# A change to a kernel

A Trainium2 kernel in raw Bass. Each change is traced through the code before it is run; then its result is given, and at the end why.

## The inputs

From the reference program:

~~~python
kernel_name = 'mk_decoder_postln_d2_seqx_r8_03e50f'
~~~

The reference program's inputs, by name, type and shape:

~~~text
x: float32 [128, 64, 128]
ctx_1024: float32 [128, 64, 128]
mask_Bx1xS2_if1: int32 [128, 1, 64]
L0_attn_Wq: float32 [128, 128]
L0_attn_Wk: float32 [128, 128]
L0_attn_Wv: float32 [256, 128]
L0_attn_Wg: float32 [256, 128]
L0_attn_Wgk1: float32 [32, 128]
L0_attn_Wgk2: float32 [128, 32]
L0_attn_bgk2: float32 [128]
L0_attn_Wout: float32 [128, 256]
L0_attn_rms_w: float32 [64]
L0_xattn_Wq: float32 [128, 128]
L0_xattn_bq: float32 [128]
L0_xattn_Wk: float32 [128, 128]
L0_xattn_bk: float32 [128]
L0_xattn_Wo: float32 [128, 128]
L0_xattn_bo: float32 [128]
L0_ffn_w_gate: float32 [512, 128]
L0_ffn_w_up: float32 [512, 128]
L0_ffn_w_down: float32 [128, 512]
L1_attn_W_attn: float32 [128, 384]
L1_attn_b_attn: float32 [384]
L1_attn_W_proj: float32 [128, 128]
L1_attn_b_proj: float32 [128]
L1_attn_temperature: float32 [1]
L1_xattn_Wq: float32 [128, 128]
L1_xattn_Wk: float32 [128, 128]
L1_xattn_Wv: float32 [128, 128]
L1_xattn_Wo: float32 [128, 128]
L1_ffn_base_w: float32 [128, 128]
L1_ffn_base_b: float32 [128]
L1_ffn_lora_A: float32 [128, 8]
L1_ffn_lora_B: float32 [8, 8, 128]
L1_ffn_router_w: float32 [8, 128]
L1_ffn_router_b: float32 [8]
~~~

## The kernel

This version passes the check below. Parts that the changes do not touch are left out, as marked.

~~~python
from contextlib import ExitStack
import numpy as np
import concourse.bass as bass
from concourse import mybir
SUBLAYERS = 6
NSEQ, SEQ, D = 128, 64, 128
P = 128
TILE = 2 * SEQ
NT = NSEQ * SEQ // TILE
G = 4
NG = NT // G
GW = G * TILE
H, HD = 16, 8
OH = H // 2
QH = H // 4
GH, GDK, GDV = 4, 32, 64
LEVELS = 6
HALF = SEQ // 2
DECAYS = (2 * LEVELS - 1) * HALF
NODES = LEVELS * HALF + HALF
INNER = 512
E, R = 8, 8
# ... lines 23 to 38 left out
def constants():
# ... lines 40 to 43 left out
    for level in range(LEVELS):
        up, low, m = level_tokens(level)
# ... lines 46 to 58 left out
    for half in range(2):
        for e in range(2):
            at = (2 * e + half) * HD
# ... lines 62 to 108 left out
        before = slotted[i - 1] if i else None
        after = slotted[i + 1] if i + 1 < len(slotted) else mix
# ... lines 111 to 127 left out
    before = slotted[-1]
# ... lines 129 to 132 left out
class Counts:
# ... lines 134 to 152 left out
    def await_nth(self, eng, name, g, n, per):
        self.wait(eng, name, g * per + n)
# ... lines 155 to 157 left out
    def free_group(self, eng, name, g, per, turn=2):
        if not (isinstance(g, int) and g < turn):
            self.wait(eng, name, (g - turn) * per + per)
# ... lines 161 to 181 left out
    b.stats = sb("stats", [P, 2, G, 6], F32)
# ... lines 183 to 188 left out
def vector_residual(nc, eng, sh, b, c, g, p, t, out_ps):
    c.await_tile(eng, "out_done", g, t)
# ... lines 191 to 195 left out
    nc.vector.bn_stats(b.stats[:, p, t, :], b.h[:, p, t, :]).then_inc(c["stats"], 1)
# ... lines 197 to 199 left out
def pool_variance(nc, eng, sh, b, c, g, p):
    st = b.stats[:, p, :, :]
    half = D // 2
    c.await_tile(eng, "stats", g, G - 1)
# ... lines 204 to 221 left out
def scalar_normalise(nc, eng, sh, b, c, g, p, t):
    c.await_nth(eng, "rstd", g, NORM_OPS, NORM_OPS)
    nc.scalar.activation(tokens(sh, g, t, 1), b.h[:, p, t, :], ACT.Identity,
                         bias=b.nshift[:, p, t:t + 1], scale=b.rstd[:, p, t:t + 1]).then_inc(c["norm"], 1)
def quads(S):
    return S[:, :].rearrange("q (r n) -> q r n", n=512)[:, :, 0:QH * SEQ].rearrange("q r (j k) -> q r j k", k=SEQ)
def tensor_scores(nc, S, still, spread, start=True, stop=True):
# ... lines 229 to 252 left out
def attention_over_keys(nc, sh, ac, am, prev):
    with ExitStack() as ctx:
# ... lines 255 to 277 left out
        kT, qT = sb("kT", [P, 2, GW]), sb("qT", [P, 2, GW])
# ... lines 279 to 290 left out
        S = bank("S", 4)
# ... lines 292 to 326 left out
        def _(pool):
# ... lines 328 to 330 left out
            def early(g, p, part):
# ... lines 332 to 335 left out
                if part == (3 if causal else 1):
                    c.await_nth(pool, "kT", g, 1, 1)
# ... lines 338 to 349 left out
        def _(pe):
# ... lines 351 to 367 left out
            def turn_x(g, p):
# ... lines 369 to 373 left out
                else:
                    c.await_nth(pe, "kT", g, 1, 1)
# ... lines 376 to 380 left out
            def early(g, p, part):
# ... lines 382 to 389 left out
                if part == 4:
                    c.await_nth(pe, "kT" if causal else "xT", g, 1, 1)
# ... lines 392 to 461 left out
            def output(g, p, t):
                c.await_tile(pe, "oT", g, t)
                nc.tensor.matmul(OB[t % 2][:, 2 * P:2 * P + D], oT[:, t % 2, :], wo[0 if g < NG else 1][:, :], start=True, stop=True) \
                    .then_inc(c["out_done"], 1)
# ... lines 466 to 479 left out
        def _(act):
            def keys(g, p):
                c.await_nth(act, "k_done", g, 1, 1)
                c.free_group(act, "spread", g, QH)
                nc.scalar.activation(kT[:, p, :], E_[:, :], ACT.Identity, bias=bk[:, 0:1] if g < NG else 0.0) \
                    .then_inc(c["kT"], 1)
# ... lines 486 to 489 left out
            def early(g, p, part):
# ... lines 491 to 498 left out
                if part == 4:
                    c.await_nth(act, "q_done", g, 1, 1)
                    c.free_tile(act, "scores", g, G - 1)
                    nc.scalar.activation(qT[:, p, :], E_[:, :], ACT.Identity, bias=bq[:, 0:1] if causal else 0.0,
                                         scale=qscale[0 if causal else 1][:, 0:1]).then_inc(c["qT"], 1)
# ... lines 504 to 521 left out
            def second(g, p, t):
                if n := back(g, p, t, 1, 2 * NG):
                    take(*n, 1)
                if n := back(g, p, t, 0, 2 * NG):
# ... lines 526 to 530 left out
                    nc.scalar.activation(pexp[:, tt % 2, :], pe_in[:, tt % 2, :], ACT.Exp).then_inc(c["exp"], 1)
# ... lines 532 to 580 left out
def attention_over_queries(nc, sh, a, prev):
    with ExitStack() as ctx:
# ... lines 583 to 606 left out
        kT, qT = sb("kT", [P, 2, GW]), sb("qT", [P, 2, GW])
        vtok = sb("vtok", [P, 2, G, D])
        spread[0] = sb("spread0", [P, G, 2, QH, SEQ])
        S = bank("S", 4)
# ... lines 611 to 625 left out
        c.last = {**{n: ("exp", NT) for n in range(4)}, 4: ("v", NG), 5: ("oT", NT), 6: ("oT", NT), 7: ("h", NT)}
        stage.normed = lambda eng, g: eng.wait_ge(c["norm"], (g + 1) * G)
        @stage.on("sync")
        def _(sp):
            for g in range(NG):
                c.free_group(sp, "k_done", g, 1)
# ... lines 632 to 683 left out
        def _(pe):
            def project(w, src, name):
                nc.tensor.matmul(E_[:, :], w[:, :], src, start=True, stop=True).then_inc(c[name], 1)
            def early(g, p, part):
# ... lines 688 to 691 left out
                if part == 0:
                    c.free_group(pe, "v", g, 1, turn=1)
# ... lines 694 to 701 left out
                if part == 3:
                    c.await_nth(pe, "qT", g, 1, 1)
                    pe.wait_ge(c[f"ctx{p}"], (g - p) * 8 + 16)
                    project(wk, cT[:, p, :], "k_done")
                if part == 5:
                    c.await_nth(pe, "kT", g, 1, 1)
                    for t in range(G):
                        last = nc.tensor.transpose(E_[:, t * TILE:(t + 1) * TILE], kT[:, p, t * TILE:(t + 1) * TILE],
                                                   sh.ident[:, :])
                    last.then_inc(c["v_done"], 1)
            def scores(g, p, t):
                if g == 0 and t == 0:
                    prev.c.freed(pe, 0, 1, 2, 3)
                if t == 0:
                    c.await_nth(pe, "spread", g, QH, QH)
                    c.await_nth(pe, "kT", g, 1, 1)
                c.free_last(pe, "sub", g, t, 1)
                c.free_last(pe, "direct", g, t, 1)
                tensor_scores(nc, S, kT[:, p, t * TILE:(t + 1) * TILE], spread[p][:, t, :, :, :]) \
# ... lines 721 to 735 left out
            def output(g, p, t):
# ... lines 737 to 740 left out
                nc.tensor.matmul(OUT[:, t * D:(t + 1) * D], oT[:, t % 2, :, :].rearrange("q s k -> q (s k)"), wo[:, :],
                                 start=True, stop=True).then_inc(c["out_done"], 1)
# ... lines 743 to 752 left out
        def _(act):
            def early(g, p, part):
                if g == 0 and part == 0:
                    act.wait_ge(c["prep"], PREP)
                if part == 0:
                    c.await_nth(act, "xT_done", g, 1, 1)
                    c.free_group(act, "q_done", g, 1)
                    nc.scalar.activation(b.xT[:, p, :], E_[:, :], ACT.Copy).then_inc(c["xT"], 1)
                if part == 1:
                    c.await_nth(act, "q_done", g, 1, 1)
                    c.free_group(act, "spread", g, QH)
                    nc.scalar.activation(qT[:, p, :], E_[:, :], ACT.Identity, bias=bq[:, 0:1], scale=qscale[:, 0:1]) \
                        .then_inc(c["qT"], 1)
                if part == 3:
                    c.await_nth(act, "k_done", g, 1, 1)
                    c.free_tile(act, "scores", g, G - 1)
                    c.free_group(act, "v_done", g, 1)
                    nc.scalar.activation(kT[:, p, :], E_[:, :], ACT.Identity, bias=bk[:, 0:1]).then_inc(c["kT"], 1)
# ... lines 771 to 775 left out
            def first(g, p, t):
                if n := back(g, p, t, 3):
                    gg, _, tt = n
                    c.await_tile(act, "pv", gg, tt)
                    c.free_last(act, "out_done", gg, tt, 2)
# ... lines 781 to 783 left out
            def second(g, p, t):
                if n := back(g, p, t, 0):
# ... lines 786 to 790 left out
                    for r in range(LEFT, 4):
                        for j in range(QH):
                            h = QH * r + j
                            last = nc.scalar.activation(pexp[:, tt, h * SEQ:(h + 1) * SEQ], quads(S)[:, r, j, :], ACT.Exp,
                                                        bias=least[:, tt % 2, h:h + 1], scale=-1.0,
# ... lines 796 to 798 left out
                    nc.scalar.activation(pexp[:, tt, :].rearrange("q (r j k) -> q r j k", r=4, j=QH)[:, 0:LEFT, :, :],
                                         pe_in[:, tt % 2, :, :, :], ACT.Exp, scale=-1.0).then_inc(c["exp"], 1)
# ... lines 801 to 845 left out
def gated_linear_attention(nc, sh, a):
    with ExitStack() as ctx:
# ... lines 848 to 852 left out
        VW = GH * GDV
        wq, wk = sb("wq", [P, D]), sb("wk", [P, D])
        wvg = sb("wvg", [P, 2 * VW])
# ... lines 856 to 858 left out
        bias, ones = sb("bias", [3, G, D], BF16), sb("ones", [3, P], BF16)
# ... lines 860 to 862 left out
        kT = sb("kT", [P, 2, GW])
        za, ze, zl = (sb(n, [P, GW]) for n in ("za", "ze", "zl"))
        g_ = sb("g_", [P, 2, GW])
        vg = sb("vg", [P, 2, G, 2 * VW])
        ex = sb("ex", [P, 2 * G, DECAYS])
        up = sb("up", [P, LEVELS - 1, 2 * G, HALF])
        low = sb("low", [P, LEVELS - 1, GW])
        node = sb("node", [P, NODES], I32)
        sh.early_end = nc.sbuf_base
        at = sb("at", [P, 2, GH, 2, SEQ])
        gate = sb("gate", [P, 2, G, VW])
        o = sb("o", [P, 2, G, VW])
        sq = sb("sq", [P, 2, 2, VW])
        ss = sb("ss", [P, 2, G * GH])
        sse, lns, r0, r1, r2, r3, rs = (sb(n, [P, G * GH]) for n in ("sse", "lns", "r0", "r1", "r2", "r3", "rs"))
        y = sb("y", [P, 2, 2, VW])
        yg = sb("yg", [P, 2, 2, VW])
        yT = sb("yT", [P, 2, 2, VW])
# ... lines 881 to 883 left out
        b.stats, b.mv = sb("stats", [P, 2, G, 6]), sb("mv", [P, 2, G, 2])
        b.ve, b.rstd, b.shift, b.nshift = (sb(n, [P, 2, G]) for n in ("ve", "rstd", "shift", "nshift"))
        sh.first_end = nc.sbuf_base
        sh.second_end = sh.first_end + 3 * INNER * 4
        GP = bank("GP", GH)
        E2 = bank("E", 2)
        EA, EB = E2[:, 0:512], E2[:, 512:1024]
        OB, OUT = bank("OB"), bank("OUT")
        gram_blocks = GP[:, :].rearrange("q (b w) -> q b w", w=256)
# ... lines 893 to 899 stand in the diff
        ZEROS = 4
        loads = [(wg1[:, :], a["Wgk1"]), (wg2[:, :], a["Wgk2_T"]),
                 (b3[:, :], a["bgk2"].rearrange("(a n) -> a n", a=1).to_broadcast([3, D])),
                 (wq[:, :], a["Wq_T"]), (wk[:, :], a["Wk_T"]), (wvg[:, 0:VW], a["Wv_T"]), (wvg[:, VW:], a["Wg_T"]),
                 (wout[:, :, :], a["Wout_T"].rearrange("(f q) n -> q f n", f=2)),
                 (rms[0:GDV, :], a["rms_w"].rearrange("(q a) -> q a", a=1)),
                 (rms[GDV:P, :], a["rms_w"].rearrange("(q a) -> q a", a=1)),
                 (decay[:, :], sh.dram["decay_sums"]), (node[:, :], sh.dram["node_mask"])]
# ... lines 908 to 924 left out
        def await_pair(eng, name, g, i, n, per):
            eng.wait_ge(c[name], g * 2 * per + i * per + n)
        stage = Stage(sh, c, loads)
        c.last = {**{n: ("at", 2 * NG * AT) for n in range(GH)}, 4: ("ex", NG * G), 5: ("yT", 2 * NG),
# ... lines 929 to 931 left out
        def _(pool):
            nc.gpsimd.memset(at[:, :, :, :, :], 0.0).then_inc(c["zeros"], 1)
            nc.gpsimd.memset(ones[:, :], 1.0).then_inc(c["zeros"], 1)
            pool.wait_ge(c["zeros"], 2)
            nc.gpsimd.memset(low[:, :, :], 0.0).then_inc(c["zeros"], 1)
# ... lines 937 to 939 left out
            def keys_and_fine(g, p, i):
                c.await_nth(pool, "ex", g, 2 * i + 2, G)
                c.await_nth(pool, "kT", g, 1, 1)
                free_pair(pool, "gram", g, i, 1, 1)
                seqs = slice(4 * i, 4 * i + 4)
                for level in range(LEVELS - 1):
                    nc.gpsimd.tensor_tensor(
                        halves(low[:, level, i * 256:(i + 1) * 256].rearrange("q (s k) -> q s k", k=SEQ), level, False),
                        nodes(ex[:, seqs, level * SEQ + HALF:(level + 1) * SEQ], level),
                        halves(kT[:, p, i * 256:(i + 1) * 256].rearrange("q (s k) -> q s k", k=SEQ), level, False),
                        ALU.mult).then_inc(c["low"], 1)
                level = LEVELS - 2
                nc.gpsimd.tensor_tensor(nodes(up[:, level, seqs, :], level),
                                        nodes(ex[:, seqs, level * SEQ:level * SEQ + HALF], level),
                                        halves(qu[:, p, seqs, 0:SEQ], level, True), ALU.mult).then_inc(c["fine"], 1)
                free_pair(pool, "gram", g, i, 1, 2)
                nc.gpsimd.tensor_tensor(qu[:, p, seqs, SEQ:],
                                        ex[:, seqs, DECAYS - HALF:],
                                        qu[:, p, seqs, 1:SEQ:2], ALU.mult).then_inc(c["fine"], 1)
            def squares(g, p, i):
                await_pair(pool, "o", g, i, 1, 1)
# ... lines 961 to 969 stand in the diff
            def norm_scales(g, p):
                c.await_nth(pool, "moments", g, G, G)
                c.free_group(pool, "norm", g, G)
                nc.gpsimd.tensor_scalar(b.ve[:, p, :], b.mv[:, p, :, 1], 1.0, LN_EPS, ALU.mult, ALU.add) \
                    .then_inc(c["rstd"], 1)
                c.await_nth(pool, "rstd", g, 1, 4)
                nc.gpsimd.tensor_tensor(b.rstd[:, p, :], b.ve[:, p, :], sh.neg_half[:, :], ALU.pow) \
# ... lines 977 to 983 left out
            def body(g, p, ahead):
# ... lines 985 to 987 left out
                if live(g):
                    keys_and_fine(g, p, 1)
                if l:
                    gated(g - 1, 1 - p, 1)
                if k:
                    norm_scales(g - 2, p)
                ahead(0)
# ... lines 995 to 1000 stand in the diff
                ahead(3)
                if n:
                    keys_and_fine(g + 1, 1 - p, 0)
            def drain(n):
                if n == 0:
                    norm_scales(NG - 2, 0)
                if n == 1:
# ... lines 1008 to 1013 left out
        def _(pe):
# ... lines 1015 to 1021 left out
            def turn_x(g, p):
                sh.arrived(pe, g)
                if g >= 1:
                    c.await_nth(pe, "ex", g - 1, G, G)
# ... lines 1026 to 1029 left out
            def gate_logits(g, p):
                c.await_nth(pe, "xT", g, 1, 1)
                nc.tensor.matmul(EA[:, :], ones[:, :], bias[:, :, :].rearrange("q t n -> q (t n)"), start=True, stop=False)
# ... lines 1033 to 1040 left out
            def keys(g, p):
                c.await_nth(pe, "qT", g, 1, 1)
                nc.tensor.matmul(EB[:, :], wk[:, :], b.xT[:, p, :], start=True, stop=True).then_inc(c["k_done"], 1)
            def values_and_gates(g, p, t, bank_):
                nc.tensor.matmul(bank_[:, :], b.xT[:, p, t * TILE:(t + 1) * TILE], wvg[:, :],
                                 start=True, stop=True).then_inc(c["vg_done"], 1)
            def decay_sums(g, p, t):
# ... lines 1048 to 1051 left out
                last.then_inc(c["ex_done"], 1)
            def gram(g, p, i):
                free_back(pe, "at", g, i, AT, 1)
                for level in range(LEVELS):
                    if level < LEVELS - 2:
                        await_pair(pe, "up", g, i, level + 1, UP)
                    else:
                        await_pair(pe, "fine", g, i, level - (LEVELS - 2) + 1, FINE)
                    if level < LEVELS - 1:
                        await_pair(pe, "low", g, i, level + 1, LOW)
                    for t in range(2):
                        for s_ in range(2):
                            for h in range(GH):
# ... lines 1065 to 1067 left out
                                if level < LEVELS - 1:
                                    last = nc.tensor.matmul(GP[s_ * SEQ:(s_ + 1) * SEQ, col:col + HALF],
                                                            low[rows, level, key], up[rows, level, seq, :],
                                                            start=True, stop=True)
                                else:
                                    last = nc.tensor.matmul(GP[s_ * SEQ:(s_ + 1) * SEQ, col:col + SEQ + HALF],
                                                            kT[rows, p, key], qu[rows, p, seq, :],
                                                            start=True, stop=True)
                last.then_inc(c["gram"], 1)
            def mix(g, p, i):
                await_pair(pe, "at", g, i, AT, AT)
                free_back(pe, "o", g, i, 1, 1)
                for t in range(2):
                    for h in range(GH):
                        for s_ in range(2):
                            rows = slice(s_ * SEQ, (s_ + 1) * SEQ)
                            last = nc.tensor.matmul(OB[rows, t * VW + h * GDV:t * VW + (h + 1) * GDV],
                                                    at[rows, i, h, t, :], vg[rows, p, 2 * i + t, h * GDV:(h + 1) * GDV],
                                                    start=True, stop=True)
                last.then_inc(c["o_done"], 1)
            def turn(g, i, bank_):
                await_pair(pe, "yg", g, i, 1, 1)
                for t in range(2):
                    for f in range(2):
                        last = nc.tensor.transpose(bank_[:, t * VW + f * P:t * VW + (f + 1) * P],
                                                   yg[:, i, t, f * P:(f + 1) * P], sh.ident[:, :])
                last.then_inc(c["yT_done"], 1)
            def output(g, i):
                await_pair(pe, "yT", g, i, 1, 1)
# ... lines 1097 to 1101 left out
                last.then_inc(c["out_done"], 1)
            def body(g, p, ahead):
# ... lines 1104 to 1106 left out
                if m:
                    c.await_nth(pe, "ex", g, 3, G)
# ... lines 1109 to 1113 left out
                if l:
                    if m:
                        c.await_nth(pe, "ex", g, G, G)
# ... lines 1117 to 1120 left out
                if n:
                    if l:
                        await_pair(pe, "yT", g - 1, 0, 1, 1)
                    queries(g + 1, 1 - p)
                if m:
                    c.await_nth(pe, "vg", g, G, G)
# ... lines 1127 to 1130 left out
                if m:
                    gram(g, p, 1)
                ahead(2)
                if n:
# ... lines 1135 to 1137 left out
                    c.await_nth(pe, "kT", g + 1, 1, 1)
                    values_and_gates(g + 1, 1 - p, 1, EB)
                    c.await_nth(pe, "vg", g + 1, 1, G)
                if l:
                    if not n:
                        await_pair(pe, "yT", g - 1, 0, 1, 1)
                    turn(g - 1, 1, EA if n else EB)
                ahead(3)
                if n:
                    if m:
                        await_pair(pe, "o", g, 0, 1, 1)
                    values_and_gates(g + 1, 1 - p, 2, OB)
                    c.await_nth(pe, "vg", g + 1, 2, G)
                    if l:
                        await_pair(pe, "yT", g - 1, 1, 1, 1)
                    decay_sums(g + 1, 1 - p, 0)
                if m:
                    if n:
                        c.await_nth(pe, "vg", g + 1, 3, G)
                    mix(g, p, 1)
                if n:
                    c.await_nth(pe, "ex", g + 1, 1, G)
                    decay_sums(g + 1, 1 - p, 1)
                    if m:
                        await_pair(pe, "o", g, 1, 1, 1)
                    else:
                        c.await_nth(pe, "vg", g + 1, 3, G)
                    values_and_gates(g + 1, 1 - p, 3, OB)
                    c.await_nth(pe, "ex", g + 1, 2, G)
                    decay_sums(g + 1, 1 - p, 2)
                    gram(g + 1, 1 - p, 0)
            def drain(n):
# ... lines 1170 to 1172 left out
                if n == 1:
                    await_pair(pe, "yT", NG - 2, 1, 1, 1)
                    turn(NG - 1, 0, EB)
                    await_pair(pe, "o", NG - 1, 1, 1, 1)
# ... lines 1177 to 1182 left out
        def _(act):
            nc.scalar.preload_act_table_set("natural_log_exp_and_others")
# ... lines 1185 to 1187 left out
            def inputs(g, p):
                c.await_nth(act, "xT_done", g, 1, 1)
                c.free_group(act, "vg_done", g, G)
                nc.scalar.activation(b.xT[:, p, :], EA[:, :], ACT.Copy).then_inc(c["xT"], 1)
            def softplus(g):
                c.await_nth(act, "z_done", g, 1, 1)
                c.free_group(act, "g", g, 1, turn=1)
                nc.scalar.activation(za[:, :], EA[:, :], ACT.Abs).then_inc(c["za"], 1)
            def softplus_rest(g):
                c.await_nth(act, "za", g, 1, 1)
                nc.scalar.activation(ze[:, :], za[:, :], ACT.Exp, scale=-1.0).then_inc(c["ze"], 1)
                c.await_nth(act, "ze", g, 1, 1)
                nc.scalar.activation(zl[:, :], ze[:, :], ACT.Ln, bias=1.0).then_inc(c["zl"], 1)
            def queries(g, p):
                c.await_nth(act, "q_done", g, 1, 1)
                c.free_group(act, "gram", g, 2)
                nc.scalar.activation(qu[:, p, :, 0:SEQ], EB[:, :].rearrange("q (s k) -> q s k", k=SEQ), ACT.Copy) \
# ... lines 1205 to 1219 stand in the diff
                    free_pair(act, "up", g, t // 2, UP, 1)
                    free_pair(act, "low", g, t // 2, LOW, 1)
                    free_pair(act, "fine", g, t // 2, FINE, 1)
                nc.scalar.activation(ex[:, 2 * t:2 * t + 2, :],
                                     E2[:, :].rearrange("q (s n) -> q s n", n=512)[:, :, 0:DECAYS], ACT.Exp) \
                    .then_inc(c["ex"], 1)
            def cross(g, i):
                await_pair(act, "gram", g, i, 1, 1)
                free_back(act, "o_done", g, i, 1, 2)
                for s_ in range(2):
                    rows = slice(s_ * SEQ, s_ * SEQ + HALF)
                    last = nc.scalar.activation(at[rows, i, :, :, HALF:].rearrange("q h t k -> q (h t) k"),
                                                gram_blocks[rows, :, 0:HALF], ACT.Copy)
                last.then_inc(c["cross"], 1)
            def outputs(g, p, i):
                await_pair(act, "o_done", g, i, 1, 1)
                if i == 0:
                    c.free_group(act, "y", g, 2)
                nc.scalar.activation(o[:, p, 2 * i:2 * i + 2, :], OB[:, :].rearrange("q (t n) -> q t n", n=VW), ACT.Copy) \
                    .then_inc(c["o"], 1)
            def inverse_roots(g):
                c.await_nth(act, "r", g, 1, R)
                nc.scalar.activation(lns[:, :], sse[:, :], ACT.Ln).then_inc(c["r_ln"], 1)
                c.await_nth(act, "r_ln", g, 1, 1)
                nc.scalar.activation(r0[:, :], lns[:, :], ACT.Exp, scale=-0.5).then_inc(c["r_exp"], 1)
            def turned(g, i, bank_):
                await_pair(act, "yT_done", g, i, 1, 1)
                free_pair(act, "out_done", g, i, 1, 1)
                nc.scalar.activation(yT[:, i, :, :], bank_[:, :].rearrange("q (t n) -> q t n", n=VW), ACT.Copy) \
                    .then_inc(c["yT"], 1)
            def normalise(g, p, t):
                c.await_nth(act, "rstd", g, 4, 4)
                nc.scalar.activation(tokens(sh, g, t, 1), b.h[:, p, t, :], ACT.Identity,
                                     bias=b.nshift[:, p, t:t + 1], scale=b.rstd[:, p, t:t + 1]).then_inc(c["norm"], 1)
            def body(g, p, ahead):
                m, n, l, k = live(g), live(g + 1), live(g - 1), live(g - 2)
# ... lines 1256 to 1263 stand in the diff
                    turned(g - 1, 0, EB)
                ahead(0)
                if n:
                    softplus(g + 1)
                    queries(g + 1, 1 - p)
                    softplus_rest(g + 1)
                if m:
# ... lines 1271 to 1277 stand in the diff
                    values_and_gates(g + 1, 1 - p, 0, EA)
                    values_and_gates(g + 1, 1 - p, 1, EB)
                if l:
                    turned(g - 1, 1, EA if n else EB)
                ahead(3)
                if n:
                    values_and_gates(g + 1, 1 - p, 2, OB)
                if k:
# ... lines 1286 to 1314 left out
        def _(dve):
# ... lines 1316 to 1336 left out
            nc.vector.tensor_copy(bias[:, :, :], b3[:, :].unsqueeze(1).to_broadcast([3, G, D])).then_inc(c["split"], 1)
            dve.wait_ge(c["zeros"], ZEROS)
            def log_decay(g, p):
                c.await_nth(dve, "zl", g, 1, 1)
                c.free_group(dve, "ex_done", g, G)
                nc.vector.scalar_tensor_tensor(g_[:, p, :], EA[:, :], 0.0, zl[:, :], ALU.min, ALU.subtract) \
                    .then_inc(c["g"], 1)
            def keys(g, p):
                c.await_nth(dve, "k_done", g, 1, 1)
                c.free_group(dve, "gram", g, 2)
                nc.vector.tensor_copy(kT[:, p, :], EB[:, :]).then_inc(c["kT"], 1)
            def upper(g, p, i):
                c.await_nth(dve, "ex", g, 2 * i + 2, G)
                c.await_nth(dve, "qT", g, 1, 1)
                free_pair(dve, "gram", g, i, 1, 1)
                seqs = slice(4 * i, 4 * i + 4)
                for level in range(LEVELS - 2):
                    nc.vector.tensor_tensor(nodes(up[:, level, seqs, :], level),
                                            nodes(ex[:, seqs, level * SEQ:level * SEQ + HALF], level),
                                            halves(qu[:, p, seqs, 0:SEQ], level, True), ALU.mult).then_inc(c["up"], 1)
            def place(g, p, i):
                await_pair(dve, "cross", g, i, 1, 1)
                blocks = at[:, i, :, :, :].rearrange("q h t k -> q (h t) k")
                n = 0
                for level in range(1, LEVELS - 1):
                    m, pieces = span(level)
                    if level > 1:
                        await_pair(dve, "at", g, i, n, AT)
                    nc.vector.copy_predicated(
# ... lines 1366 to 1368 left out
                        nodes(gram_blocks[:, :, level * HALF:(level + 1) * HALF], level)).then_inc(c["at"], 1)
                    n += 1
                base = (LEVELS - 2) * HALF
                await_pair(dve, "at", g, i, n, AT)
                nc.vector.copy_predicated(blocks, node[:, base:base + SEQ].unsqueeze(1).to_broadcast([P, 2 * GH, SEQ]),
                                          gram_blocks[:, :, (LEVELS - 1) * HALF:(LEVELS - 1) * HALF + SEQ]) \
                    .then_inc(c["at"], 1)
                await_pair(dve, "at", g, i, n + 1, AT)
                nc.vector.copy_predicated(blocks[:, :, 1:SEQ:2],
                                          node[:, base + SEQ:].unsqueeze(1).to_broadcast([P, 2 * GH, HALF]),
                                          gram_blocks[:, :, (LEVELS - 1) * HALF + SEQ:]).then_inc(c["at"], 1)
            def sum_squares(g, p, i):
                await_pair(dve, "sq", g, i, 1, 1)
# ... lines 1382 to 1384 left out
            def mean_square(g, p):
                c.await_nth(dve, "ss", g, 2, 2)
                c.free_group(dve, "r", g, R, turn=1)
                nc.vector.tensor_scalar(sse[:, :], ss[:, p, :], 1.0 / GDV, LN_EPS, ALU.mult, ALU.add).then_inc(c["r"], 1)
            def refine_roots(g):
# ... lines 1390 to 1396 left out
                c.free_group(dve, "y", g, 2, turn=1)
                nc.vector.tensor_tensor(rs[:, :], r3[:, :], r0[:, :], ALU.mult).then_inc(c["r"], 1)
            def scaled(g, p, i):
                c.await_nth(dve, "r", g, R, R)
                free_pair(dve, "yg", g, i, 1, 1)
# ... lines 1402 to 1406 left out
            def residual(g, p, i):
                if i == 0:
                    c.free_group(dve, "norm", g, G)
                await_pair(dve, "out_done", g, i, 1, 1)
# ... lines 1411 to 1413 left out
                await_pair(dve, "h", g, i, 1, 1)
                for t in (2 * i, 2 * i + 1):
                    nc.vector.bn_stats(b.stats[:, p, t, :], b.h[:, p, t, :]).then_inc(c["stats"], 1)
            def moments(g, p):
                c.await_nth(dve, "stats", g, G, G)
                c.free_group(dve, "rstd", g, 4)
                for t in range(G):
                    nc.vector.bn_aggr(b.mv[:, p, t, :], b.stats[:, p, t, :]).then_inc(c["moments"], 1)
# ... lines 1422 to 1463 left out
def quantised_ffn(nc, sh, a, prev):
    with ExitStack() as ctx:
# ... lines 1466 to 1474 left out
        b.stats = sb("stats", [P, 2, G, 6])
# ... lines 1476 to 1501 left out
        c.new("out_done", "h", "stats", "moments", "rstd", "norm", "weights", "ones", "wabs", "wsum", "wprep", "prep",
# ... lines 1503 to 1510 left out
        c.last = {0: ("hh", NT), 1: ("hh", NT), 2: ("hh", NT), 3: ("hh", NT), 4: ("xqT", NG), 5: ("hqT", NT),
                  6: ("h", NT), 7: ("h", NT)}
        stage.normed = lambda eng, g: eng.wait_ge(c["norm"], g + 1)
        @stage.on("gpsimd")
        def _(pool):
            nc.gpsimd.memset(ones[:, :], 1.0).then_inc(c["ones"], 1)
            nc.gpsimd.memset(back_off[:, :], -HALF_OFFSET).then_inc(c["ones"], 1)
            def early(g, p, part):
                if g == 0 and part == 0:
                    pool.wait_ge(c["prep"], 1)
                if part == 0:
# ... lines 1522 to 1526 left out
                    c.free_group(pool, "xr", g, 1)
# ... lines 1528 to 1532 left out
                    c.free_group(pool, "xqT_done", g, 1)
# ... lines 1534 to 1556 left out
            def norm_scales(g, p):
                c.await_nth(pool, "rstd", g, 1, 3)
                c.free_group(pool, "norm", g, 1)
# ... lines 1560 to 1567 left out
        def _(pe):
# ... lines 1569 to 1575 left out
            def early(g, p, part):
# ... lines 1577 to 1580 left out
                if part == 2:
                    c.await_nth(pe, "xr", g, 1, 1)
                    c.free_group(pe, "xqT", g, 1, turn=1)
# ... lines 1584 to 1587 left out
            def slot(g, p, t):
# ... lines 1589 to 1607 left out
                if n := back(g, p, t, 2):
# ... lines 1609 to 1614 left out
                    last.then_inc(c["out_done"], 1)
            return Part(early, (slot,), 2, parts=G, prepare=prepare)
        @stage.on("scalar")
        def _(act):
            def early(g, p, part):
                if g == 0 and part == 0:
                    act.wait_ge(c["ones"], 2)
                if part == 2:
                    c.await_nth(act, "xqT_done", g, 1, 1)
                    c.free_group(act, "gu", g, 2 * G)
                    nc.scalar.activation(xqT[:, p, :], XT[:, 0:GW], ACT.Identity, bias=back_off[:, 0:1]) \
                        .then_inc(c["xqT"], 1)
            def normalise(g, p):
                c.await_nth(act, "rstd", g, 3, 3)
                for t in range(G):
                    last = nc.scalar.activation(tokens(sh, g, t, 1), b.h[:, p, t, :], ACT.Identity,
                                                bias=b.nshift[:, p, t:t + 1], scale=b.rstd[:, p, t:t + 1])
                last.then_inc(c["norm"], 1)
            def slot(g, p, t):
                if n := back(g, p, t, 2):
                    gg, _, tt = n
                    c.await_tile(act, "hqT_done", gg, tt)
                    c.free_last(act, "out_done", gg, tt, 2)
                    nc.scalar.activation(hqT[:, tt % 2, :], HT[:, 0:INNER], ACT.Identity, bias=back_off[:, 0:1]) \
                        .then_inc(c["hqT"], 1)
                if n := back(g, p, t, 0):
                    gg, pp, tt = n
                    if gg == 0 and tt == 0:
                        nc.scalar.preload_act_table_set("silu_and_others")
# ... lines 1644 to 1647 left out
                    nc.scalar.activation(sg[:, tt % 2, :], GB[tt % 2][:, :], ACT.Silu,
                                         scale=gs[:, pp, tt:tt + 1]).then_inc(c["sg"], 1)
# ... lines 1650 to 1653 left out
        def _(dve):
# ... lines 1655 to 1682 left out
            def early(g, p, part):
# ... lines 1684 to 1686 left out
                c.free_group(dve, "gs", g, 1)
                c.free_group(dve, "floors", g, 2)
                c.free_group(dve, "xp", g, 1)
# ... lines 1690 to 1712 left out
            def residual(g, p, t):
                c.await_tile(dve, "out_done", g, t)
                c.await_tile(dve, "ho", g, t)
                if t == 0:
                    c.free_group(dve, "norm", g, 1)
# ... lines 1718 to 1720 left out
            def stats(g, p, t):
                c.await_tile(dve, "h", g, t)
                nc.vector.bn_stats(b.stats[:, p, t, :], b.h[:, p, t, :]).then_inc(c["stats"], 1)
            def moments(g, p):
                c.await_tile(dve, "stats", g, G - 1)
                c.free_group(dve, "rstd", g, 3)
                for t in range(G):
                    nc.vector.bn_aggr(b.mv[:, p, t, :], b.stats[:, p, t, :]).then_inc(c["moments"], 1)
# ... lines 1729 to 1734 left out
            def slot(g, p, t):
# ... lines 1736 to 1741 left out
                if out:
                    residual(*out)
                    stats(*out)
# ... lines 1745 to 1750 left out
def lora_mixture(nc, sh, a, prev):
    with ExitStack() as ctx:
# ... lines 1753 to 1763 left out
        b.stats, b.mv = sb("stats", [P, 2, G, 6]), sb("mv", [P, 2, G, 2])
# ... lines 1765 to 1769 left out
        bias, ones = kept("bias", [3, 2, D], BF16), kept("ones", [3, P], BF16)
# ... lines 1771 to 1774 left out
        outer = sb("outer", [P, 2, G, E * R])
        outerT = sb("outerT", [P, 2, 2, TILE])
        SM = [bank(f"SM{i}") for i in range(2)]
        OUT0 = bank("OUT0", 2)
        XT, OT = bank("XT"), bank("OT")
        OUT = [OUT0, bank("OUT1", 2)]
        c = Counts(sh, nc, "mix")
        c.new("weights", "zeros", "split", "scaled")
# ... lines 1783 to 1789 stand in the diff
                 (weights[:, :], a["base_w_T"]), (small[:, 0:E], a["router_w_T"]), (small[:, E:], a["lora_A"]),
                 (lora[0:E * R, :], a["lora_B"].rearrange("e r n -> (e r) n")),
                 (lora[E * R:P, :], a["lora_B"].rearrange("e r n -> (e r) n"))]
        NW = 16 * len(loads)
        stage = Stage(sh, c, loads)
        stage.normed = lambda eng, g: c.wait(eng, "norm", (g + 1) * G)
        def logits_of(g):
            return SM[g % 2][:, 0:G * W].rearrange("q (t n) -> q t n", n=W)
# ... lines 1798 to 1823 left out
        def _(pe):
# ... lines 1825 to 1847 left out
            def turn_outer(g, p):
# ... lines 1849 to 1851 left out
                free(pe, "outerT", g, 1, 1)
# ... lines 1853 to 1857 left out
            def outputs(g, p):
# ... lines 1859 to 1862 left out
                for i in range(2):
                    nc.tensor.matmul(out[:, i * 512:i * 512 + 2 * D], ones[:, :], bias[:, :, :].rearrange("q t n -> q (t n)"),
                                     start=True, stop=False)
                for t in range(G):
                    at = t % 2 * 512 + t // 2 * D
                    nc.tensor.matmul(out[:, at:at + D], xT[:, g % 4, t * TILE:(t + 1) * TILE], weights[:, :],
                                     start=False, stop=False)
                c.await_nth(pe, "outerT", g, 1, 1)
                for t in range(G):
                    rows, at = slice((t % 2) * E * R, (t % 2 + 1) * E * R), t % 2 * 512 + t // 2 * D
                    last = nc.tensor.matmul(out[:, at:at + D], outerT[rows, p, t // 2, :], lora[rows, :],
                                            start=False, stop=t >= 2)
                last.then_inc(c["out_done"], 1)
# ... lines 1876 to 1886 left out
        def _(act):
            def inputs(g):
                c.await_nth(act, "xT_done", g, 1, 1)
                free(act, "out_done", g, 1, 4)
                nc.scalar.activation(xT[:, g % 4, :], XT[:, :], ACT.Copy).then_inc(c["xT"], 1)
            def exponentials(g):
                c.await_nth(act, "lg", g, 1, 1)
                nc.scalar.activation(ee[:, :, :], lg[:, :, :], ACT.Exp).then_inc(c["ee"], 1)
            def turned(g, p):
                c.await_nth(act, "outerT_done", g, 1, 1)
                free(act, "out_done", g, 1, 2)
                nc.scalar.activation(outerT[:, p, :, :].rearrange("q i n -> q (i n)"), OT[:, 0:2 * TILE], ACT.Copy) \
                    .then_inc(c["outerT"], 1)
            def normalise(g, p):
                c.await_nth(act, "rstd", g, 4, 4)
                for t in range(G):
                    nc.scalar.activation(tokens(sh, g, t, 1), b.h[:, p, t, :], ACT.Identity,
                                         bias=b.nshift[:, p, t:t + 1], scale=b.rstd[:, p, t:t + 1]).then_inc(c["norm"], 1)
# ... lines 1905 to 1915 left out
        def _(dve):
            def prepare(stage_, g):
                if stage_ == 0 and g == 8:
# ... lines 1919 to 1938 left out
                    nc.vector.tensor_copy(bias[:, :, :], b3[:, 0:D].unsqueeze(1).to_broadcast([3, 2, D])).then_inc(c["split"], 1)
# ... lines 1940 to 1948 left out
            def gates(g, p):
                c.await_nth(dve, "ee", g, 1, 1)
                nc.vector.tensor_reduce(esum[:, :], ee[:, :, :], X, ALU.add).then_inc(c["route"], 1)
                c.await_nth(dve, "route", g, 1, 3)
                nc.vector.reciprocal(rm[:, :], esum[:, :]).then_inc(c["route"], 1)
                c.await_nth(dve, "route", g, 2, 3)
                nc.vector.tensor_tensor(gt[:, :, :], ee[:, :, :], rm[:, :].unsqueeze(2).to_broadcast([P, G, E]), ALU.mult) \
                    .then_inc(c["route"], 1)
                c.await_nth(dve, "route", g, 3, 3)
                free(dve, "outerT_done", g, 1, 2)
                nc.vector.tensor_tensor(
                    outer[:, p, :, :].rearrange("q j (e r) -> q j e r", r=R),
                    logits_of(g)[:, :, E:].unsqueeze(2).to_broadcast([P, G, E, R]),
                    gt[:, :, :].unsqueeze(3).to_broadcast([P, G, E, R]), ALU.mult).then_inc(c["outer"], 1)
            def residual(g, p):
                c.await_nth(dve, "out_done", g, 1, 1)
# ... lines 1965 to 1971 left out
                for t in range(G):
                    nc.vector.bn_stats(b.stats[:, p, t, :], b.h[:, p, t, :]).then_inc(c["stats"], 1)
            def moments(g, p):
                c.await_nth(dve, "stats", g, G, G)
                free(dve, "rstd", g, 4, 2)
                for t in range(G):
                    nc.vector.bn_aggr(b.mv[:, p, t, :], b.stats[:, p, t, :]).then_inc(c["moments"], 1)
            def body(g):
# ... lines 1980 to 1983 left out
                if live(g + 1):
                    gates(g + 1, (g + 1) % 2)
# ... lines 1986 to 1989 left out
def decoder(nc, d, out):
    sh = Shared()
    sh.dram, sh.counts = d, []
    with ExitStack() as ctx:
# ... lines 1994 to 1996 left out
        sh.xs = kept("xs", [P, NT * D])
# ... lines 1998 to 2009 left out
        w, bias = d["L1_attn_W_attn"], d["L1_attn_b_attn"]
        gla = gated_linear_attention(nc, sh, of("L0_attn_"))
        cross = attention_over_queries(nc, sh, dict(
            wq=d["L0_xattn_Wq"], wk=d["L0_xattn_Wk"], wo=d["L0_xattn_Wo"],
            bq=d["L0_xattn_bq"], bk=d["L0_xattn_bk"], bo=d["L0_xattn_bo"], ctx_T=d["ctx_T"]), gla)
        ffn = quantised_ffn(nc, sh, of("L0_ffn_"), cross)
        sh.context_read = lambda eng: eng.wait_ge(cross.c["k_done"], NG)
        keys = attention_over_keys(nc, sh, dict(
            wq=w[:, 0:D], wk=w[:, D:2 * D], wv=d["L1_attn_Wv_parity"], wo=d["L1_attn_W_proj"],
            bq=bias[0:D], bk=bias[D:2 * D], bv=bias[2 * D:3 * D], bo=d["L1_attn_b_proj"],
# ... lines 2020 to 2023 left out
        stages = [gla, cross, ffn, keys, mix]
        with nc.Block() as block:
            @block.sync
            def _(sp):
# ... lines 2028 to 2037 left out
                cross.load(sp)
                mix.load(sp)
                cross.programs["sync"](sp)
# ... lines 2041 to 2093 left out
~~~

## The check

Each version is built for the chip and then run in the instruction-level simulator with its race detector on. The run must end, and the outputs must be finite and agree with the reference within bounds. A version can fail by a data race, a semaphore race, a deadlock, NaN or inf, wrong values, a read of memory that it has not written, or a refusal by the build. The simulator fills memory that was never written with NaN and refuses most reads of bytes that still belong to an earlier tile. The race detector takes semaphore waits and drains, with what follows from them, as order. Queue order serves between TensorE's matmuls and transposes, except in the row-tile case below; on another engine it does not order a compute instruction's write after an earlier compute instruction's read, whatever the distance. It also counts as data races, when nothing orders them, two engines on one PSUM bank and 32-partition quadrant, reads included; two matmuls from different row tiles of one tiling mode into one bank and quadrant; and two Pool instructions in which different Q7 cores both read or both write the same 16 partitions, the cores being counted from each operand's start partition. A wait on an engine's compute instruction covers its earlier compute instructions. Most reads of SBUF or PSUM bytes last written under another tensor's name are refused, padding included.

## Change 1, to the kernel above

~~~diff
--- before.py
+++ after.py
@@ -893,7 +893,7 @@
         c = Counts(sh, nc, "gla")
         c.new("weights", "zeros", "split", "scaled", "wz_done", "wz",
               "xT_done", "xT", "z_done", "za", "ze", "zl", "g", "q_done", "qT", "k_done", "kT",
-              "vg_done", "vg", "gate", "ex_done", "ex", "up", "fine", "low", "gram", "cross", "at", "o_done", "o",
+              "vg_done", "vg", "sigmoid", "gate", "ex_done", "ex", "up", "fine", "low", "gram", "cross", "at", "o_done", "o",
               "sq", "ss", "r", "r_ln", "r_exp", "y", "yg", "yT_done", "yT", "out_done", "h", "stats", "moments",
               "rstd", "norm")
         UP, FINE, LOW, AT, R = LEVELS - 2, 2, LEVELS - 1, LEVELS, 5
@@ -961,9 +961,14 @@
                 free_pair(pool, "ss", g, i, 1, 1)
                 nc.gpsimd.tensor_tensor(sq[:, i, :, :], o[:, p, 2 * i:2 * i + 2, :], o[:, p, 2 * i:2 * i + 2, :], ALU.mult) \
                     .then_inc(c["sq"], 1)
+            def gate_products(g, p):
+                c.await_nth(pool, "sigmoid", g, 3, 3)
+                for i in range(2):
+                    nc.gpsimd.tensor_tensor(gate[:, p, 2 * i:2 * i + 2, :], gate[:, p, 2 * i:2 * i + 2, :],
+                                            vg[:, p, 2 * i:2 * i + 2, VW:], ALU.mult).then_inc(c["gate"], 1)
             def gated(g, p, i):
                 await_pair(pool, "y", g, i, 1, 1)
-                c.await_nth(pool, "gate", g, 1, 1)
+                await_pair(pool, "gate", g, i, 1, 1)
                 free_pair(pool, "yT_done", g, i, 1, 1)
                 nc.gpsimd.tensor_tensor(yg[:, i, :, :], y[:, i, :, :], gate[:, p, 2 * i:2 * i + 2, :], ALU.mult) \
                     .then_inc(c["yg"], 1)
@@ -995,6 +1000,7 @@
                 ahead(1)
                 if live(g):
                     squares(g, p, 0)
+                    gate_products(g, p)
                 ahead(2)
                 if live(g):
                     squares(g, p, 1)
@@ -1205,15 +1211,21 @@
                     .then_inc(c["qT"], 1)
             def values_and_gates(g, p, t, bank_):
                 if t == 0:
-                    c.free_group(act, "gate", g, 1)
+                    c.free_group(act, "gate", g, 2)
                     c.free_group(act, "o_done", g, 2)
                 c.await_nth(act, "vg_done", g, t + 1, G)
                 nc.scalar.activation(vg[:, p, t, :], bank_[:, :], ACT.Copy).then_inc(c["vg"], 1)
-            def gates(g, p):
-                c.await_nth(act, "vg", g, G, G)
-                c.free_group(act, "yg", g, 2)
-                nc.scalar.activation(gate[:, p, :, :], vg[:, p, :, VW:], ACT.Silu).then_inc(c["gate"], 1)
-                nc.scalar.preload_act_table_set("natural_log_exp_and_others")
+            def gates(g, p, step):
+                if step == 0:
+                    c.await_nth(act, "vg", g, G, G)
+                    c.free_group(act, "yg", g, 2)
+                    nc.scalar.activation(gate[:, p, :, :], vg[:, p, :, VW:], ACT.Exp, scale=-1.0).then_inc(c["sigmoid"], 1)
+                if step == 1:
+                    c.await_nth(act, "sigmoid", g, 1, 3)
+                    nc.scalar.activation(gate[:, p, :, :], gate[:, p, :, :], ACT.Ln, bias=1.0).then_inc(c["sigmoid"], 1)
+                if step == 2:
+                    c.await_nth(act, "sigmoid", g, 2, 3)
+                    nc.scalar.activation(gate[:, p, :, :], gate[:, p, :, :], ACT.Exp, scale=-1.0).then_inc(c["sigmoid"], 1)
             def decays(g, t):
                 c.await_nth(act, "ex_done", g, t + 1, G)
                 if t % 2 == 0:
@@ -1256,8 +1268,11 @@
                 if l:
                     inverse_roots(g - 1)
                 if m:
+                    gates(g, p, 0)
                     cross(g, 0)
+                    gates(g, p, 1)
                     decays(g, 3)
+                    gates(g, p, 2)
                 if n:
                     inputs(g + 1, 1 - p)
                 if l:
@@ -1271,7 +1286,6 @@
                     outputs(g, p, 0)
                 ahead(1)
                 if m:
-                    gates(g, p)
                     cross(g, 1)
                 ahead(2)
                 if n:
@@ -1783,7 +1797,7 @@
         c.adopt(sh.counts[0], {
             "xT_done": ("xT_done", NG), "xT": ("xT", NG), "small": ("z_done", NG), "mx": ("za", NG), "lg": ("ze", NG),
             "ee": ("zl", NG), "route": ("g", NG), "outer": ("q_done", NG), "outerT_done": ("qT", NG),
-            "outerT": ("k_done", NG), "out_done": ("kT", NG), "h": ("gate", NG), "stats": ("vg", NT),
+            "outerT": ("k_done", NG), "out_done": ("kT", NG), "h": ("gate", 2 * NG), "stats": ("vg", NT),
             "moments": ("ex", NT), "rstd": ("o", 2 * NG), "norm": ("h", 2 * NG)})
         loads = [(b3[:, 0:D], a["base_b"].rearrange("(a n) -> a n", a=1).to_broadcast([3, D])),
                  (b3[:, D:], a["router_b"].rearrange("(a n) -> a n", a=1).to_broadcast([3, E])),
~~~

### Trace

1. The hunks.
 - Count list: adds the semaphore "sigmoid".
 - Pool: new `gate_products(g, p)` waits for sigmoid 3 of 3, multiplies `gate[:, p]` in place by `vg[:, p, ..., VW:]` in two halves, and increments "gate" twice.
 - `gated` waits for "gate" per pair.
 - Pool body: `gate_products` stands between `squares(g, p, 0)` and `squares(g, p, 1)`.
 - ScalarE: `values_and_gates` frees on "gate" with per=2. The Silu and its table preload go, and `gates` becomes Exp, Ln, Exp in three steps.
 - ScalarE body: the steps are interleaved with `cross(g, 0)` and `decays(g, 3)`, and the old call is removed.
 - `lora_mixture`: adopts "gate" with a total of 2*NG.

2. Counts. NT = 64, G = 4, NG = 16. "sigmoid" gains 3 per group: group 0 reaches 1, 2, 3, group 7 reaches 24, and group 15 reaches 48. Step 1 waits g*3+1, step 2 waits g*3+2, and Pool waits g*3+3, all matching. "gate" gains 2 per group: g*2+1 and g*2+2, ending at 32. `await_pair(pool, "gate", g, i, 1, 1)` waits g*2+i+1. `free_group(act, "gate", g, 2)` waits (g-2)*2+2, the end of group g-2. The adopted base 2*NG = 32 equals the final value. Only ScalarE increments "sigmoid" and only Pool increments "gate" inside this stage, so no wait can be met by a foreign increment.

3. Arithmetic. Step 0 gives exp(-x), step 1 gives ln(1 + exp(-x)), and step 2 gives exp(-ln(1 + exp(-x))) = sigmoid(x). Pool multiplies by x, which is SiLU. Could exp(-x) overflow? That needs x below about -88, and nothing printed suggests projections of that size. The Trainium skill's page on ScalarE measures exp off by at most 165 ULP on [1,2), a small relative error. `bias=1.0` and `scale=-1.0` already occur in `softplus_rest`, so the immediates are legal.

4. Tables. Does removing `preload_act_table_set` leave a wrong set active? `def _(act)` begins with a preload of "natural_log_exp_and_others". The printed functions of this stage are Copy, Abs, Exp, Ln and Identity. The ScalarE page says that set has both exp and ln and that the cheap functions are filler in every set. With Silu gone nothing printed switches the set away.

5. In-place chain on `gate[:, p]`. Each ScalarE step waits for the previous step's increment, so queue order is not relied on. Pool waits for the third, which covers the earlier ScalarE writes to both `gate` and `vg` (step 0 waited for vg G of G). The two Pool products touch columns 0:2 and 2:4, disjoint, all starting at partition 0, so Q7 core k serves the same partitions in each. The operands are SBUF tensors, which GpSimd can reach. `gated` then waits on Pool's own "gate" increment.

6. Reuse of the `gate` slot. Step 0 for g overwrites slot p, last used by g-2. `c.free_group(act, "yg", g, 2)` waits (g-2)*2+2: for g = 2 that is 2, both `gated(0, ...)` products. These follow the `gate_products(0)` accesses on Pool, and a wait covers earlier instructions. For g = 15 it is 28, the end of group 13. Closed by that line.

7. Reuse of the `vg` slot. Pool now reads `vg[:, p, ..., VW:]`, previously read only by ScalarE and PE. The next writer is `values_and_gates(g + 2, p, 0)`, with `c.free_group(act, "gate", g, 2)` at t == 0. For group 2 it waits for gate 2, which Pool gives only after reading both halves of group 0. With per=1 left in place it would have waited for 1, after one half only; the diff changes this. The step 0 read is also behind it, through sigmoid to Pool's increment. PE's read keeps its own `free_group(act, "o_done", g, 2)`. Later t values follow those waits on the ScalarE queue.

8. Deadlock at the earlier place. Step 0 of body(g) needs vg 4 of group g. ScalarE's body(g), printed whole as far as the old `gates` call, holds no `values_and_gates(g, ..., 3)`, so that evacuation belongs to body(g-1) or an earlier part; it precedes step 0 on the same engine. The yg wait names group g-2. In body(g-1) ScalarE runs `turned(g-2, 1, ...)`, which waits for yT_done, which PE's `turn` gives only after `await_pair(pe, "yg", g-2, 1, 1, 1)`. So it is already met when body(g) begins.

9. Pool side. `gate_products(g)` stalls Pool until sigmoid 3 of g, produced between `cross(g, 0)` and `inputs(g + 1)`. Does step 2 depend on Pool work after that stall? `cross(g, 0)` needs gram(g, 0), whose low and fine factors come from `keys_and_fine(g, ..., 0)` at the end of Pool's body(g-1). `decays(g, 3)` sits at odd t and has no free_pair. Pool's preceding `squares(g, p, 0)` waits for `outputs(g, p, 0)`, issued on ScalarE after step 2 anyway. Thus sigmoid is already complete when Pool arrives. `values_and_gates(g+1, ..., 0)` waits for gate of g-1, from Pool's body(g-1). No cycle appears.

10. Last groups. `gate_products(15)` runs in body(15) under `live(g)`, and `gated(15, ...)` comes in body(16) or the drain, after it. `vg` lies below `sh.early_end`, so a following stage may reuse those bytes early. The waits that release that region are left out, and whether they cover Pool's new read cannot be settled from printed lines. Pool's `squares(15, p, 1)` follows the product, so a release through sq or anything downstream covers it. No other printed wait uses "gate" with the old count.

11. Resources. No tensor is added, so SBUF is unchanged. One semaphore is added against the 256 on the core, of which some are reserved. The gla list becomes 46 names, but the total over all stages cannot be formed.

12. Forecast. No printed line yields a fault. The riskiest new access is Pool's read of `vg`, closed between groups by `c.free_group(act, "gate", g, 2)`. The remaining doubt is the early reuse of that region by the next stage and the semaphore budget. The version is expected to pass.

Verdict before the run: it passes the check (chance of passing: 80 in 100).

### Result

The version passed the check. It also gave the right result on a Trainium2 chip.

## Why change 1 passed

A near version failed with a data race:

~~~text
RaceCondition: Single-core race (core 0)
READ(mix_h) without proper synchronization with prior op WRITE(mix_h) which is DVE instruction #2404, but this READ is only synchronized with DVE instructions through #2402.
Prior Instruction I-32157 : DVE TensorTensor wait:S[gla_kT]>=17 out=[dt.float32@mix_h_set:[[1024, 128], [128, 2], [256, 2], [1, 128]]] in=[dt.float32@mix_OUT0_set:[[1024, 128], [512, 2], [1, 256]], dt.float32@xs_set:[[8192, 128], [128, 2], [256, 2], [1, 128]]] op=AluOpType.add  update:S[gla_gate]++1
[cut]
~~~

From that version to this one:

~~~diff
--- before.py
+++ after.py
@@ -1798,5 +1798,5 @@
             "xT_done": ("xT_done", NG), "xT": ("xT", NG), "small": ("z_done", NG), "mx": ("za", NG), "lg": ("ze", NG),
             "ee": ("zl", NG), "route": ("g", NG), "outer": ("q_done", NG), "outerT_done": ("qT", NG),
-            "outerT": ("k_done", NG), "out_done": ("kT", NG), "h": ("gate", NG), "stats": ("vg", NT),
+            "outerT": ("k_done", NG), "out_done": ("kT", NG), "h": ("gate", 2 * NG), "stats": ("vg", NT),
             "moments": ("ex", NT), "rstd": ("o", 2 * NG), "norm": ("h", 2 * NG)})
         loads = [(b3[:, 0:D], a["base_b"].rearrange("(a n) -> a n", a=1).to_broadcast([3, D])),
~~~

The easiest place to break is the hand-over of the "gate" count to `lora_mixture`. By the code NG is 16. `gate_products` now increments "gate" twice a group, so it ends at 32, and the mixture reuses that semaphore for "h" through `"h": ("gate", 2 * NG)`. A wait on "h" of group 0 must therefore ask for 33.

The near version kept `("gate", NG)`. Its wait would ask for 16 + 1 = 17, and the highest, for group 15, for 32, so every one is already met by the 32 increments of the first stage. The message shows that: the writer of `mix_h` is the DVE `TensorTensor` of group 0 (`wait:S[gla_kT]>=17`, that is 16 + 1 on the adopted "out_done"), with `update:S[gla_gate]++1`, and a later read is ordered only through DVE #2402, not #2404. The reader is cut off; likely it is `bn_stats` on `b.h`, on the same engine. The checker's own rule needs a wait or an explicit drain here, and the Trainium skill's page on VectorE measured stale reads after a write between two consecutive DVE ops with no semaphore between them.

Inside the first stage, `c.free_group(act, "gate", g, 2)` holds the next `vg` writer back until both Pool products are done.

The trace in hindsight. The forecast was right. Step 2 decided it, with "The adopted base 2*NG = 32 equals the final value", though it did not say that a base of 16 would let every "h" wait pass early.

Step 7 is false where it calls the `VW:` columns "previously read only by ScalarE and PE": PE's `mix` reads `h * GDV` to `(h + 1) * GDV`, columns 0 to 255, and VW is 256, so among the printed reads only ScalarE's old `gates` took those columns.

Step 3 guessed at the range of x; the pass settles it for the test's inputs only. Steps 8 and 10 rested on left-out lines: where `values_and_gates(g, ..., 3)` is called, and who releases `vg` early. The pass closes both, and step 11's semaphore budget.

To carry over. When a change alters how often a semaphore is incremented per group, check every later stage that adopts it: its base must equal the new final count; with a base that is too low, its waits are met by old increments.
